# A change to a kernel

A Trainium2 kernel in raw Bass. Each change is traced through the code before it is run; then its result is given, and at the end why.

## The inputs

From the reference program:

~~~python
kernel_name = 'mk_recurrent_d2_jaxref_r8_53f242'
~~~

The reference program's inputs, by name, type and shape:

~~~text
L0_attn_x: float32 [8, 512, 128]
L0_attn_Wq: float32 [2, 128, 128]
L0_attn_Wk: float32 [128, 128]
L0_attn_Wv: float32 [128, 128]
L0_attn_Wo: float32 [128, 256]
L0_ffn_router_w: float32 [8, 128]
L0_ffn_w1_w: float32 [8, 512, 128]
L0_ffn_w1_b: float32 [8, 512]
L0_ffn_w2_w: float32 [8, 128, 512]
L0_ffn_w2_b: float32 [8, 128]
L0_ffn_wg_w: float32 [8, 512, 128]
L0_ffn_wg_b: float32 [8, 512]
L1_attn_conv_w: float32 [128, 7]
L1_attn_norm1_w: float32 [128]
L1_attn_norm2_w: float32 [128]
L1_attn_Wdecay: float32 [128, 128]
L1_attn_bdecay: float32 [128]
L1_attn_Wgate: float32 [128, 128]
L1_attn_bgate: float32 [128]
L1_attn_state_scale: float32 []
L1_attn_Wk: float32 [128, 32]
L1_attn_M: float32 [32, 32]
L1_attn_Wmem: float32 [32, 128]
L1_attn_mem_scale: float32 []
L1_attn_Wc: float32 [384, 128]
L1_attn_bc: float32 [128]
L1_attn_Wup: float32 [128, 512]
L1_attn_Wg: float32 [128, 512]
L1_attn_Wdown: float32 [512, 128]
L1_ffn_weight: float32 [128, 128]
L1_ffn_aux_weight1: float32 [128, 128]
L1_ffn_aux_weight2: float32 [128, 128]
L1_ffn_bias: float32 [128]
~~~

## The kernel

This version passes the check below. Parts that the changes do not touch are left out, as marked.

~~~python
from contextlib import ExitStack
import numpy as np
import concourse.bass as bass
from concourse import mybir
F32 = mybir.dt.float32
BF16 = mybir.dt.bfloat16
U32 = mybir.dt.uint32
I32 = mybir.dt.int32
ALU = mybir.AluOpType
ACT = mybir.ActivationFunctionType
AX = mybir.AxisListType
P = 128
NSEQ, SEQ = 8, 512
TPS = SEQ // P
NT = NSEQ * TPS
E, F = 8, 512
FC = F // P
TAPS = 7
PAD = TAPS - 1
SLOT_TILES = 2 * NT + E - 1
SLOTS = SLOT_TILES * P
ROW = P + 2
FILL = 9
TOKENS = NT * P
LN_EPS, RMS_EPS = 1e-5, 1e-6
# ... lines 26 to 33 left out
SCAT_BURST = 4
C_ROUNDS = (SLOT_TILES - WBUFS) // WBUFS
def stores(u):
# ... lines 37 to 43 stand in the diff
C_PAD = C_TAG + 4 * NT
C_EXN = C_PAD + FILL
C_ALL = C_EXN + E
BELOW = -3.0e38
ULP_IS_P = P * 2.0 ** 23
V_N1, V_N2, V_BDEC, V_BGATE, V_BC, V_BF, V_CONV, V_ALL = 0, 1, 2, 3, 4, 5, 6, 6 + TAPS
def build(nc, t, out):
    ctx = ExitStack()
    with ctx:
        def sb(name, shape, dt=F32):
            return ctx.enter_context(nc.sbuf_tensor(name, shape, dt))
        def sem(name):
            return ctx.enter_context(nc.semaphore(name))
        X = sb("X", [P, NT, P])
        XR = sb("XR", [P, NT, ROW])
        XN = XR[:, :, 0:P]
        XNT = sb("XNT", [P, NT * P])
        SA = sb("SA", [P, NT, P])
        WGE = sb("WGE", [P, E, F])
        WB = WGE[:, 0:WBUFS, :]
        WU = WGE[:, WBUFS:WBUFS + 2, :]
        W1E = sb("W1E", [P, E, F])
        W2E = sb("W2E", [P, E, FC, P])
        SPARE = sb("SPARE", [P, E, F])
        BGT = sb("BGT", [P, E, FC])
# ... lines 69 to 71 left out
        VEC = sb("VEC", [P, V_ALL])
        WQK = sb("WQK", [P, 3, P])
        ROUT = sb("ROUT", [P, E])
        VO = sb("VO", [P, 3, P])
        CVO = sb("CVO", [P, 2, P])
        YO = [sb(f"YO{u}", [P, P]) for u in range(2)]
        ROPE = sb("ROPE", [P, 4, SEQ])
        W3 = sb("W3", [P, 8, P])
        WMT = sb("WMT", [P, 32])
        MWK = sb("MWK", [32, 32 + P])
        WUP = sb("WUP", [P, F])
# ... lines 83 to 89 stand in the diff
        GF = sb("GF", [P, P])
        CHN = sb("CHN", [P, 3, P])
        HB = sb("HB", [P, 2])
        BFC = sb("BFC", [P, 3, P], BF16)
        ONB = sb("ONB", [P, P], BF16)
        HALF = sb("HALF", [P, NT])
        MEAN = sb("MEAN", [P, 1])
# ... lines 97 to 99 left out
        RSTD = sb("RSTD", [P, NT])
# ... lines 101 to 104 left out
        TEXP = sb("TEXP", [P, SLOT_TILES], I32)
# ... lines 106 to 151 left out
        QT, U = [None, None], [None, None]
# ... lines 153 to 159 left out
        PR = [rb.take(SEQ) for _ in range(2)]
        PT = [rb.take(SEQ) for _ in range(2)]
        O0 = [rb.take(P) for _ in range(4)]
        NM = rb.take(NS)
        DEN = rb.take(NS)
# ... lines 165 to 167 left out
        XT = [rc.take(P) for _ in range(2)]
        ZB = [rc.take(FC, P) for _ in range(2)]
        HT = [rc.take(FC, P) for _ in range(2)]
        free = [w[:, e, :] for w in (WGE, SPARE) for e in range(E)]
        def take():
            return free.pop(0)
# ... lines 174 to 178 left out
        SQR = take()
        H2 = take()
        G1 = take()
        OF = take()
        LOC = take()
        CLP = take()
# ... lines 185 to 190 stand in the diff
        SSE, RS = (small[:, (16 + n) * TPS:(17 + n) * TPS] for n in range(2))
        NMR1 = small[:, 24 * TPS:25 * TPS]
# ... lines 193 to 198 stand in the diff
        R1, RRMS = RV1[:, 0:TPS], RV1[:, TPS:2 * TPS]
        UU = W1E[:, 0:FC, :]
        SIL = W1E[:, FC:FC + 2, :]
        HP1 = W2E[:].rearrange("p e c d -> p (e c d)")[:, 0:PAD + SEQ]
        CUM = W2E[:].rearrange("p e c d -> p (e c d)")[:, 2 * SEQ:3 * SEQ + 1]
        Y0 = XR[:].rearrange("p n d -> p (n d)")[:, 0:NT * P].rearrange("p (n d) -> p n d", d=P)
        Y1 = XNT[:].rearrange("p (n d) -> p n d", d=P)
        B = [ctx.enter_context(nc.psum_tensor(f"bank{i}", [P, 512], F32)) for i in range(8)]
# ... lines 207 to 263 left out
        c_wu = sem("c_wu")
# ... lines 265 to 274 left out
        w_t1, w_c1, w_t2, w_c2, w_t3, w_c3, w_f1, w_d1, w_f2, w_ready = (
            sem(n) for n in ("w_t1", "w_c1", "w_t2", "w_c2", "w_t3", "w_c3", "w_f1", "w_d1", "w_f2", "w_ready"))
        w_am = sem("w_am")
# ... lines 278 to 280 left out
        d_mo, d_g0, d_sg, d_x1, d_mv, d_r, d_xn, d_tr, d_xnt, d_ht = (
            sem(n) for n in ("d_mo", "d_g0", "d_sg", "d_x1", "d_mv", "d_r", "d_xn", "d_tr", "d_xnt", "d_ht"))
        d_dg, d_td, d_tg, d_cum, d_w, d_v, d_sta, d_comb, d_taps, d_mix, d_sq, d_ss, d_sse, d_rs, d_bc, d_h2 = (
            sem(n) for n in ("d_dg", "d_td", "d_tg", "d_cum", "d_w", "d_v", "d_sta", "d_comb", "d_taps", "d_mix",
# ... lines 285 to 289 left out
        d_xp, d_ve, d_vv, d_r1, d_hs, d_trh, d_da, d_gp, d_u1 = (
            sem(n) for n in ("d_xp", "d_ve", "d_vv", "d_r1", "d_hs", "d_trh", "d_da", "d_gp", "d_u1"))
        d_th = sem("d_th")
        d_loc0 = sem("d_loc0")
        d_loc = sem("d_loc")
        d_rr, d_dg0 = sem("d_rr"), sem("d_dg0")
        d_dec = sem("d_dec")
        d_zero = sem("d_zero")
        d_act = sem("d_act")
# ... lines 299 to 305 stand in the diff
        slots_x_t = slots_x.rearrange("(j p) d -> p j d", p=P)
        slots_x_b = slots_x.rearrange("(n r) d -> r n d", r=BLK)
        rows_y_t = rows_y[0:2 * TOKENS, :].rearrange("(k n p) d -> p k n d", k=2, p=P)
        @block.sync
        def _(sp):
            for b in range(NSEQ):
                sp.dma_start(X[:, b * TPS:(b + 1) * TPS, :], x_in[b]).then_inc(ld_x[b], 16)
# ... lines 313 to 315 left out
            for name, dst, count in (("wqk", WQK, ld_attn), ("vo", VO, ld_attn), ("rope", ROPE, ld_attn),
                                     ("vec", VEC, ld_l1), ("w3", W3, ld_l1), ("wmt", WMT, ld_l1)):
# ... lines 318 to 321 left out
            def stage(b, u):
                sp.dma_start(XB[:, u, :], XNT[:, bass.ds(b * SEQ, SEQ)]).then_inc(xb_ld[u], 16)
            sp.wait_ge(zero_set, 2)
            for n in range(8):
                first, end = FILL * n, min(FILL * (n + 1), SLOT_TILES)
                sp.dma_start(slots_x[first * P:end * P, :].rearrange("(p j) d -> p j d", p=P),
                             ZERO[:, 0:end - first, :]).then_inc(zero_out, 16)
# ... lines 329 to 395 left out
        def _(pool):
# ... lines 397 to 418 left out
            pool.tensor_tensor(GATE[1], DIF, GATE[0], ALU.mult).then_inc(r_gate1, 1)
# ... lines 420 to 424 left out
            def send_rows(k, group):
                for n in range(group * SCAT_BURST, (group + 1) * SCAT_BURST):
                    pool.indirect_dma_start(
                        out=slots_x, out_offset=bass.IndirectOffsetOnAxis(ap=SLOT[:, k, n:n + 1], axis=0),
# ... lines 429 to 436 left out
            for group in range(0, NT // SCAT_BURST, 2):
# ... lines 438 to 445 left out
                landed()
                pool.wait_ge(tagged, group + 3)
                send_rows(1, group + 1)
# ... lines 449 to 456 stand in the diff
            def c_send(j, q):
                pool.wait_ge(c_yo, j + 1)
                pool.indirect_dma_start(
                    out=rows_y, out_offset=bass.IndirectOffsetOnAxis(ap=DST[:, j:j + 1], axis=0),
                    in_=YO[q % 2][:], in_offset=None).then_inc(c_st[q % 2], 16)
            rows_of(0, TAGS_FIRST, 1)
            rows_of(TAGS_FIRST, SLOT_TILES, 2)
            pool.wait_ge(dst_set, 2)
            for j in range(SLOT_TILES):
                c_send(j, j % WBUFS)
            pool.wait_ge(c_y, SLOT_TILES)
            def front(b):
                tiles = slice(b * TPS, (b + 1) * TPS)
                pool.wait_ge(d_g0, b + 1)
                pool.tensor_tensor(Y0[:, tiles, :], Y0[:, tiles, :], SA[:, tiles, :], ALU.mult).then_inc(d_sg, 1)
            def add_x(b):
                tiles = slice(b * TPS, (b + 1) * TPS)
                pool.wait_ge(d_sg, b + 1)
# ... lines 475 to 486 stand in the diff
                pool.wait_ge(d_gp, b + 1)
                pool.wait_ge(d_ht, b + 1)
                pool.tensor_tensor(GTE, GTE, HP1[:, PAD:], ALU.mult).then_inc(d_u1, 1)
            def update(b):
                pool.wait_ge(d_w, b + 1)
                pool.wait_ge(d_u1, b + 1)
                pool.tensor_tensor(GTE, GTE, CLP, ALU.mult).then_inc(d_v, 1)
            def gate_out(b):
                pool.wait_ge(d_s, b + 1)
                pool.wait_ge(d_fg, b + 1)
                pool.tensor_tensor(OF, OF, G1, ALU.mult).then_inc(d_of, 1)
            def rms(b):
                pool.wait_ge(d_sse, b + 1)
                pool.tensor_tensor(RS, SSE, HALF[:, 0:TPS], ALU.pow).then_inc(d_rs, 1)
            def both(b):
                tiles = slice(b * TPS, (b + 1) * TPS)
                pool.wait_ge(d_gat[b], 16 * 2)
                pool.tensor_tensor(Y0[:, tiles, :], Y0[:, tiles, :], Y1[:, tiles, :], ALU.add).then_inc(d_mo, 1)
            pool.memset(CUM[:, 0:1], 1.0).then_inc(d_zero, 1)
            pool.memset(HP1[:, 0:PAD], 0.0).then_inc(d_zero, 1)
            pool.memset(ZERO1, 0.0).then_inc(d_zero, 1)
# ... lines 508 to 536 stand in the diff
            pe.wait_ge(one_set, 1)
            def keep_warm(bank, times):
                for _ in range(times):
                    pe.matmul(B[bank][:].rearrange("p (a b) -> p a b", b=P), ONB[:],
                              ONB[:, None, :].broadcast_to([P, 4, P]), start=True, stop=True)
            keep_warm(0, WARM_UP)
            pe.wait_ge(ld_const, 16 * N_CONST)
            def router(b):
                pe.wait_ge(a_xnt, b + 1)
                for i in range(TPS):
                    n = b * TPS + i
                    m = n % (NT // 2) * E
                    mm = pe.matmul(B[6 + 2 * b // NSEQ][:, m:m + E], XNT[:, n * P:(n + 1) * P], ROUT[:],
                                   start=True, stop=True)
                mm.then_inc(a_lg, 1)
            def transposes(b):
# ... lines 553 to 556 left out
                for i in range(TPS):
                    mm = pe.transpose(B[4 + b % 2][:, i * P:(i + 1) * P], XN[:, b * TPS + i, :], ident)
                mm.then_inc(a_tr, 1)
            def value_output():
                pe.wait_ge(ld_attn, 16 * N_ATTN)
                for h in range(2):
                    mm = pe.matmul(B[2][:, h * P:(h + 1) * P], VO[:, 0, :], VO[:, 1 + h, :], start=True, stop=True)
                mm.then_inc(vo_done, 1)
            def project(b, u, part):
# ... lines 566 to 572 left out
                free = 4 * b + {0: 0, 1: 0, 2: 1, 3: 2}[part]
# ... lines 574 to 577 left out
                if part < 3:
                    mm = pe.matmul(B[part % 2][:], WQK[:, part, :], xt, start=True, stop=True)
                else:
                    for i in (2, 3, 0, 1):
                        if i == 0:
                            pe.wait_ge(proj_free, 4 * b + 3)
                        mm = pe.matmul(B[i // 2][:, (i % 2) * 2 * P:(i % 2 + 1) * 2 * P], xt[:, i * P:(i + 1) * P],
# ... lines 585 to 599 left out
            def turn(b, k):
# ... lines 601 to 610 left out
                for j in range(i + 1):
                    mm = pe.transpose(B[4 + k % 2][:, j * P:(j + 1) * P], PR[k % 2][:, j * P:(j + 1) * P], ident)
                mm.then_inc(t_done, 1)
            def weigh(b, u, k):
# ... lines 615 to 628 left out
                for j in range(i + 1):
                    mm = pe.matmul(reg, PT[k % 2][:, j * P:(j + 1) * P], U[u][:, j, h * P:(h + 1) * P],
# ... lines 631 to 698 left out
            def c_gate(j, u, q):
# ... lines 700 to 703 left out
                for c in range(FC):
                    mm = pe.matmul(B[1 + u][:, c * P:(c + 1) * P], WB[:, q, c * P:(c + 1) * P], XT[u],
                                   start=True, stop=True)
                mm.then_inc(c_g, 1)
            def c_up(j, u, q):
# ... lines 709 to 711 left out
                for c in range(FC):
                    mm = pe.matmul(B[3 + u][:, c * P:(c + 1) * P], WU[:, u, c * P:(c + 1) * P], XT[u],
                                   start=True, stop=True)
                mm.then_inc(c_h, 1)
            def c_down(j, u, e):
# ... lines 717 to 719 left out
                for c in range(FC):
                    mm = pe.matmul(B[5 + u][:, 0:P], HT[u][:, c, :], W2E[:, bass.ds(e, 1), c, :], start=(c == 0),
# ... lines 722 to 742 left out
            pe.reg_load(e_down, TEXP[0:1, SLOT_TILES - 1:SLOT_TILES])
            c_down(SLOT_TILES - 1, (SLOT_TILES - 1) % 2, pe.snap(e_down, min_val=0, max_val=E - 1))
            def d_turn_scaled(b):
# ... lines 746 to 750 left out
                for i in range(TPS):
                    mm = pe.transpose(B[1][:, i * P:(i + 1) * P], HS1[:, i, :], ident)
                mm.then_inc(d_trh, 1)
            def d_turn(b):
                pe.wait_ge(d_xn, b + 1)
                if not (isinstance(b, int) and b == 0):
                    pe.wait_ge(d_xnt, b)
                for i in range(TPS):
                    mm = pe.transpose(B[0][:, i * P:(i + 1) * P], XN1[:, i, :], ident)
                mm.then_inc(d_tr, 1)
            def d_gates(b):
                pe.wait_ge(d_ht, b + 1)
                if not (isinstance(b, int) and b == 0):
                    pe.wait_ge(d_td, b)
# ... lines 765 to 778 stand in the diff
            def d_state(b):
                pe.wait_ge(d_sta, b + 1)
                pe.matmul(B[4][:], WST[:], STA, start=False, stop=True).then_inc(d_comb, 1)
# ... lines 782 to 786 left out
            def d_squares(b):
# ... lines 788 to 790 left out
                for i in range(TPS):
                    mm = pe.matmul(B[7][:, i:i + 1], SQR[:, i * P:(i + 1) * P], MEAN[:], start=True, stop=True)
                mm.then_inc(d_ss, 1)
            def d_roots(b):
                pe.wait_ge(d_rs, b + 1)
                for i in range(TPS):
                    mm = pe.transpose(B[7][:, i * P:(i + 1) * P], RS[:, i:i + 1].broadcast_to([P, P]), ident)
                mm.then_inc(d_bc, 1)
            def d_up(b, c, last=False):
# ... lines 800 to 804 left out
                elif c == 1:
# ... lines 806 to 813 left out
                elif c > 1:
# ... lines 815 to 817 left out
            def d_down(b, c):
                pe.wait_ge(d_uu, FC * b + (c + 1))
                mm = pe.matmul(B[7][:], WDN[:, c, :], UU[:, c, :], start=(c == 0), stop=(c == FC - 1))
                if c == FC - 1:
                    mm.then_inc(d_dn, 1)
            def d_back(b):
                pe.wait_ge(d_of, b + 1)
                pe.wait_ge(d_sil, FC * b + FC)
                for i in range(TPS):
# ... lines 827 to 833 stand in the diff
                d_ffn1(b)
                if not first:
                    d_back(b - 1)
                d_squares(b)
                if not last:
                    d_gates(b + 1)
                d_roots(b)
                if not last:
                    d_turn(b + 1)
                    d_conv(b + 1)
                d_up(b, 0)
                d_up(b, 1, last)
                d_up(b, 2)
                d_down(b, 0)
                d_up(b, 3)
                d_down(b, 1)
                d_down(b, 2)
                d_down(b, 3)
            pe.wait_ge(c_ht, SLOT_TILES)
            attend(NB, NB % 2, first=True, last=True)
            finish(NB)
            pe.wait_ge(ld_up, 16 * N_UP)
            pe.wait_ge(w_ready, 3)
            pe.wait_ge(prep, 3)
            pe.wait_ge(exp_done, NS * NSEQ)
            keep_warm(3, 8)
            pe.wait_ge(pt_done, NS * NSEQ)
            pe.wait_ge(o_done, TPS * NSEQ)
# ... lines 862 to 870 stand in the diff
            d_step(NSEQ - 1, last=True)
            d_back(NSEQ - 1)
        @block.vector
        def _(dve):
# ... lines 875 to 879 left out
            def stats(b):
                dve.wait_ge(ld_x[b], 16)
                for n in range(b * TPS, (b + 1) * TPS):
                    s = dve.bn_stats(ST[:, n, :], X[:, n, :])
                link(s)
                for n in range(b * TPS, (b + 1) * TPS):
                    s = dve.bn_aggr(MV[:, n, :], ST[:, n, :])
# ... lines 887 to 889 left out
                dve.tensor_scalar(VE[:, tiles], MV[:, tiles, 1], LN_EPS, None, ALU.add).then_inc(a_ve, 1)
            def spread(b):
                tiles = slice(b * TPS, (b + 1) * TPS)
                dve.wait_ge(a_rstd, b + 1)
                dve.scalar_tensor_tensor(out=NMR[:, tiles], in0=MV[:, tiles, 0], scalar=-1.0, in1=RSTD[:, tiles],
                                         op0=ALU.mult, op1=ALU.mult).then_inc(a_nmr, 1)
# ... lines 896 to 1098 left out
            for j in range((C_ROUNDS + 1) * WBUFS, SLOT_TILES):
                c_step(j, j % WBUFS, last=j == SLOT_TILES - 1)
            c_out(SLOT_TILES - 1, (SLOT_TILES - 1) % WBUFS, dve.snap(e_last, min_val=0, max_val=E - 1))
            own[0] = 0
            def tiles(b):
                return bass.ds(b * TPS, TPS)
            def d_early_gate(b):
                dve.wait_ge(d_th, b + 1)
                y = Y0[:, tiles(b), :]
                dve.scalar_tensor_tensor(out=y, in0=SIL[:, b, :].rearrange("p (i d) -> p i d", d=P), scalar=1.0, in1=y,
                                         op0=ALU.add, op1=ALU.mult).then_inc(d_g0, 1)
            def d_first_both():
                dve.wait_ge(d_gat[0], 16 * 2)
                dve.tensor_tensor(Y0[:, 0:TPS, :], Y0[:, 0:TPS, :], Y1[:, 0:TPS, :], ALU.add).then_inc(d_mo, 1)
            def d_first_product():
                dve.wait_ge(d_mo, 1)
                dve.tensor_tensor(SA[:, 0:TPS, :], Y0[:, 0:TPS, :], SA[:, 0:TPS, :], ALU.mult).then_inc(d_sg, 1)
            def d_first_gate():
                dve.wait_ge(d_th, 1)
                dve.wait_ge(d_sg, 1)
                dve.scalar_tensor_tensor(out=Y0[:, 0:TPS, :], in0=SIL[:, 0, :].rearrange("p (i d) -> p i d", d=P),
                                         scalar=1.0, in1=SA[:, 0:TPS, :], op0=ALU.add, op1=ALU.mult).then_inc(d_g0, 1)
                dve.wait_ge(d_g0, 1)
                d_add_x(0)
# ... lines 1123 to 1131 stand in the diff
                dve.tensor_tensor(GTE, GTE, HP1[:, PAD:], ALU.mult).then_inc(d_u1, 1)
            def d_first_update():
                dve.wait_ge(d_u1, 1)
                dve.wait_ge(d_w, 1)
                dve.tensor_tensor(GTE, GTE, CLP, ALU.mult).then_inc(d_v, 1)
            def d_add_x(b):
                dve.wait_ge(d_sg, b + 1)
                dve.scalar_tensor_tensor(out=X[:, tiles(b), :], in0=Y0[:, tiles(b), :], scalar=0.5,
                                         in1=X[:, tiles(b), :], op0=ALU.mult, op1=ALU.add).then_inc(d_x1, 1)
                dve.wait_ge(d_zero, 4)
                dve.wait_ge(d_x1, b + 1)
            def d_stats(b):
# ... lines 1144 to 1184 stand in the diff
                both = [P, 2, TPS]
                dve.scalar_tensor_tensor(out=NMR2, in0=MV1[:, None, :, 0].broadcast_to(both), scalar=-1.0,
                                         in1=RV1.rearrange("p (k i) -> p k i", k=2), op0=ALU.mult, op1=ALU.mult
                                         ).then_inc(d_nmr, 1)
            def d_decay(b):
                dve.wait_ge(d_da, b + 1)
                dve.scalar_tensor_tensor(out=DEC, in0=DEC, scalar=DECAY_LO, in1=HIGH.broadcast_to([P, SEQ]), op0=ALU.max,
                                         op1=ALU.min).then_inc(d_dec, 1)
            def d_cumulate(b):
                dve.wait_ge(d_dec, b + 1)
                dve.tensor_tensor_scan(CUM[:, 1:], DEC, ZERO1, 1.0, ALU.mult, ALU.add).then_inc(d_cum, 1)
            def d_floor(b):
# ... lines 1197 to 1199 left out
                dve.tensor_scalar(CLP, CUM[:, 0:SEQ], 1.0 / CUM_FLOOR, 1.0, ALU.mult, ALU.min).then_inc(d_w, 1)
            def d_scan(b):
# ... lines 1202 to 1204 left out
                dve.tensor_tensor_scan(STA, GTE, DEC, 0.0, ALU.add, ALU.mult).then_inc(d_sta, 1)
            def d_mixed(b):
# ... lines 1207 to 1210 left out
                dve.scalar_tensor_tensor(out=MIX, in0=B[4][:], scalar=VEC[:, V_BC:V_BC + 1], in1=XNT1, op0=ALU.add,
                                         op1=ALU.add).then_inc(d_mix, 1)
            def d_meansq(b):
                dve.wait_ge(d_ss, b + 1)
                if not (isinstance(b, int) and b == 0):
# ... lines 1216 to 1226 stand in the diff
                dve.wait_ge(d_bc, b + 1)
                dve.wait_ge(d_mix, b + 1)
                dve.scalar_tensor_tensor(out=H2, in0=B[7][:], scalar=VEC[:, V_N2:V_N2 + 1], in1=MIX, op0=ALU.mult,
                                         op1=ALU.mult).then_inc(d_h2, 1)
            def d_gated(b, c):
# ... lines 1232 to 1234 left out
                dve.tensor_tensor(UU[:, c, :], B[6 - 3 * (c % 2)][:], SIL[:, c % 2, :], ALU.mult).then_inc(d_uu, 1)
            def d_sum(b):
# ... lines 1237 to 1239 left out
                dve.tensor_tensor(OF, B[7][:], MIX, ALU.add).then_inc(d_s, 1)
            def d_add(b):
                dve.wait_ge(d_ot, b + 1)
                dve.tensor_tensor(X[:, tiles(b), :], X[:, tiles(b), :], B[5][:].rearrange("p (i d) -> p i d", d=P),
                                  ALU.add).then_inc(d_out, 1)
            def d_step(b, first=False, front=True, last=False):
# ... lines 1246 to 1252 stand in the diff
                if not last:
# ... lines 1254 to 1280 stand in the diff
                d_gated(b, 3)
                if not last:
                    d_scan(b + 1)
                d_sum(b)
            dve.wait_ge(c_gelu, FC * SLOT_TILES)
# ... lines 1286 to 1307 stand in the diff
            d_step(NSEQ - 2, front=False)
            d_step(NSEQ - 1, front=False, last=True)
            d_add(NSEQ - 1)
        @block.scalar
        def _(act):
            act.wait_ge(one_set, 1)
            act.activation(MEAN[:], ONB[:, 0:1], ACT.Copy, scale=1.0 / P).then_inc(prep, 1)
            def normalise(b):
                act.wait_ge(ld_x[b], 16)
                act.wait_ge(a_nmr, b + 1)
                for n in range(b * TPS + 1, (b + 1) * TPS):
                    s = act.activation(XN[:, n, :], X[:, n, :], ACT.Identity, bias=NMR[:, n:n + 1],
                                       scale=RSTD[:, n:n + 1])
                s.then_inc(a_xn2, 1)
            def transposed(b):
                act.wait_ge(a_tr, b + 1)
                act.activation(XNT[:, b * SEQ:(b + 1) * SEQ], B[4 + b % 2][:], ACT.Copy).then_inc(a_xnt, 1)
            def composite(step):
                if step == 0:
# ... lines 1327 to 1329 left out
                    act.activation(CHN[0:32, 0, :], B[3][0:32, 0:P], ACT.Copy).then_inc(w_c1, 1)
                    act.activation(CHN[:, 2, :], B[3][:, 3 * P:4 * P], ACT.Copy).then_inc(w_d1, 1)
                if step == 1:
                    act.wait_ge(w_t2, 1)
                    act.wait_ge(w_f2, 1)
                    act.activation(CHN[0:32, 1, :], B[3][0:32, P:2 * P], ACT.Copy).then_inc(w_c2, 1)
                    act.activation(GF[:], B[3][:, 0:P], ACT.Copy).then_inc(w_gf, 1)
                if step == 2:
                    act.wait_ge(w_t3, 1)
                    act.activation(CHN[:, 0, :], B[3][:, 2 * P:3 * P], ACT.Copy, scale=SCL[:, 1:2]).then_inc(w_c3, 1)
# ... lines 1340 to 1356 left out
            def exponent(b, k):
# ... lines 1358 to 1362 left out
                act.activation(PR[k % 2][:, 0:(i + 1) * P], B[2 + k % 2][:, 0:(i + 1) * P], ACT.Exp,
                               bias=NM[:, k:k + 1], accum_out=DEN[:, k:k + 1]).then_inc(exp_done, 1)
# ... lines 1365 to 1372 left out
            def head0(b, c):
# ... lines 1374 to 1378 left out
                act.activation(O0[c], reg, ACT.Copy, scale=RD[:, k:k + 1]).then_inc(o0_done, 1)
            def values(b, u):
                act.wait_ge(proj_full, 4 * b + 4)
                act.activation(U[u][:, 0:2, :], B[0][:].rearrange("p (i d) -> p i d", i=2), ACT.Copy)
                act.activation(U[u][:, 2:4, :], B[1][:].rearrange("p (i d) -> p i d", i=2), ACT.Copy
                               ).then_inc(proj_free, 1)
            def attend(b, u, first=False, last=False):
                for k in range(NS):
# ... lines 1387 to 1390 left out
                    if k == 0 and not first:
# ... lines 1392 to 1397 left out
                    if not (first and k == 0):
                        turned(b if k else b - 1, (k - 1) % NS)
                    if isinstance(b, int) and b == 0 and k == 1:
                        act.wait_ge(r_cnt, 1)
                        act.activation(TOTS[:, :, 1:], B[7][:, NT * E:2 * NT * E].rearrange("p (n e) -> p e n", e=E),
                                       ACT.Copy)
# ... lines 1404 to 1411 stand in the diff
                        if k == 4:
                            d_tanh(0)
                        if k == 6:
# ... lines 1415 to 1422 left out
            attend(0, 0, first=True)
            with act.Fori(0, NB // 2) as i:
                attend(i * 2 + 1, 1)
                attend(i * 2 + 2, 0)
            act.wait_ge(w_ready, 3)
            finish(NB - 1)
            def c_up_weights(j, u, e):
                if not (isinstance(j, int) and j < 2):
                    act.wait_ge(c_h, j - 1)
                act.activation(WU[:, u:u + 1, :], SPARE[:, bass.ds(e, 1), :], ACT.Copy).then_inc(c_wu, 1)
            def c_gelu_of(j, u, e):
# ... lines 1434 to 1436 left out
                for c in range(FC):
                    act.activation(ZB[u][:, c, :], B[1 + u][:, c * P:(c + 1) * P], ACT.Gelu,
                                   bias=BGT[:, bass.ds(e, 1), c]).then_inc(c_gelu, 1)
            e_next, e_this = (act.alloc_register(f"act_expert_{n}") for n in ("next", "this"))
            def c_step(j, q, last=False):
                e = act.snap(e_this, min_val=0, max_val=E - 1)
                if not last:
                    act.reg_load(e_next, TEXP[0:1, bass.ds(j + 1, 1)])
# ... lines 1445 to 1456 left out
            with act.Fori(1, C_ROUNDS) as i:
                for q in range(WBUFS):
                    c_step(i * WBUFS + q, q)
# ... lines 1460 to 1466 stand in the diff
            def d_tanh(b):
                act.wait_ge(d_mo, b + 1)
                act.activation(SIL[:, b, :], Y0[:, b * TPS:(b + 1) * TPS, :].rearrange("p i d -> p (i d)"), ACT.Tanh,
                               scale=0.5).then_inc(d_th, 1)
            def d_turned(b):
                act.wait_ge(d_trh, b + 1)
                if not (isinstance(b, int) and b == 0):
                    act.wait_ge(d_taps, b)
                    act.wait_ge(d_dg, b)
                    act.wait_ge(d_u1, b)
# ... lines 1477 to 1484 stand in the diff
                if not (isinstance(b, int) and b == 0):
                    act.wait_ge(d_f1, b)
                    act.wait_ge(d_mix, b)
                act.activation(XNT1, B[0][:], ACT.Copy).then_inc(d_xnt, 1)
            def d_decay_affine(b):
                act.wait_ge(d_td, b + 1)
                act.activation(DEC, DEC, ACT.Copy, bias=0.5, scale=0.5).then_inc(d_da, 1)
            def d_gate_tanh(b):
                act.wait_ge(d_dg, b + 1)
                if not (isinstance(b, int) and b == 0):
                    act.wait_ge(d_sta, b)
                act.activation(GTE, B[3][:], ACT.Tanh, bias=HB[:, 1:2], scale=0.5).then_inc(d_tg, 1)
            def d_gate_affine(b):
                act.wait_ge(d_tg, b + 1)
                act.activation(GTE, GTE, ACT.Copy, bias=1.0).then_inc(d_gp, 1)
            def d_decay_tanh(b):
                act.wait_ge(d_dg0, b + 1)
                if not (isinstance(b, int) and b == 0):
                    act.wait_ge(d_sta, b)
                act.activation(DEC, B[2][:], ACT.Tanh, bias=HB[:, 0:1], scale=0.5).then_inc(d_td, 1)
            def d_gates(b):
                d_gate_tanh(b)
# ... lines 1507 to 1521 stand in the diff
                s.then_inc(d_hs, 1)
            def d_square(b):
                act.wait_ge(d_mix, b + 1)
# ... lines 1525 to 1527 left out
            def d_gate1(b):
# ... lines 1529 to 1531 left out
                act.activation(G1, B[6][:], ACT.Tanh, bias=VEC[:, V_BF:V_BF + 1]).then_inc(d_act, 1)
# ... lines 1533 to 1541 left out
            def d_step(b, first=False, more=True, front=True, last=False):
                d_square(b)
                if not last:
# ... lines 1545 to 1584 stand in the diff
def _rope_tables():
    theta = (np.float32(10000.0) ** (np.float32(-2.0) * np.arange(0, P, 2, dtype=np.float32) / np.float32(P)))
    ang = np.arange(SEQ, dtype=np.float32)[None, :] * np.tile(theta.astype(np.float32), 2)[:, None]
    sign = np.where(np.arange(P) < P // 2, 1.0, -1.0).astype(np.float32)[:, None]
    cos, sin = np.cos(ang), np.sin(ang) * sign
    scale = np.float32(P ** -0.5)
    return np.ascontiguousarray(np.stack([cos, sin, cos * scale, sin * scale], axis=1).astype(np.float32))
def _constants():
# ... lines 1593 to 1598 left out
    c[:, C_TILE:C_TILE + SLOT_TILES] = P * np.arange(SLOT_TILES)
# ... lines 1600 to 1647 left out
~~~

## The check

Each version is built for the chip and then run in the instruction-level simulator with its race detector on. The run must end, and the outputs must be finite and agree with the reference within bounds. A version can fail by a data race, a semaphore race, a deadlock, NaN or inf, wrong values, a read of memory that it has not written, or a refusal by the build. The simulator fills memory that was never written with NaN and refuses most reads of bytes that still belong to an earlier tile.

## Change 1, to the kernel above

~~~diff
--- before.py
+++ after.py
@@ -37,7 +37,7 @@
     return (SLOT_TILES + 1 - u) // 2
 NB = NSEQ - 1
 LOCAL = 6
-LOCAL0 = 4
+KEPT = 4
 COMBINE_AFTER = {2: 0, 3: 1, 6: 2, 7: 3}
 C_ID, C_MASK, C_LOW, C_RESET, C_TILE = 0, 128, 256, 384, 384 + E * (NT + 1)
 C_TAG = C_TILE + SLOT_TILES
@@ -83,7 +83,7 @@
         WGT = sb("WGT", [P, F])
         WDN = sb("WDN", [P, FC, P])
         SCL = sb("SCL", [P, 2])
-        TAPW = sb("TAPW", [P, TAPS - LOCAL0, P])
+        TAPW = sb("TAPW", [P, TAPS - KEPT, P])
         XG = [sb(f"XG{u}", [P, 2 * P]) for u in range(2)]
         YB = [sb(f"YB{u}", [P, P]) for u in range(2)]
         WST = sb("WST", [P, P])
@@ -185,6 +185,7 @@
         ZERO1 = take()
         XN1 = take().rearrange("p (i d) -> p i d", i=TPS)
         HS1 = take().rearrange("p (i d) -> p i d", i=TPS)
+        TAPX = free[-1].rearrange("p (j d) -> p j d", j=KEPT)
         small = take()
         MV1 = small[:, 0:2 * TPS].rearrange("p (i s) -> p i s", s=2)
         ST1 = small[:, 8 * TPS:14 * TPS].rearrange("p (i s) -> p i s", s=6)
@@ -193,6 +194,9 @@
         NMRS = small[:, 25 * TPS:26 * TPS]
         NMR2 = small[:, 24 * TPS:26 * TPS].rearrange("p (k i) -> p k i", k=2)
         HIGH = small[:, 26 * TPS:26 * TPS + 1]
+        MV0 = small[:, 28 * TPS:30 * TPS].rearrange("p (i s) -> p i s", s=2)
+        VV0, RV0 = small[:, 30 * TPS:32 * TPS], small[:, 32 * TPS:34 * TPS]
+        NMR0 = small[:, 34 * TPS:35 * TPS]
         VV1 = small[:, 20 * TPS:22 * TPS]
         RV1 = small[:, 22 * TPS:24 * TPS]
         VLN, VRMS = VV1[:, 0:TPS], VV1[:, TPS:2 * TPS]
@@ -299,7 +303,7 @@
         d_nmr = sem("d_nmr")
         block = ctx.enter_context(nc.Block())
         def locals_done(b):
-            return LOCAL0 - 1 if isinstance(b, int) and b == 0 else (LOCAL - 1) * b + (LOCAL0 - 1)
+            return (LOCAL - 1) * b
         N_CONST, N_ATTN, N_MOE, N_L1, N_UP = 2, 3, 5, 6, 3
         x_in = t["x"].rearrange("(b i p) d -> b p i d", b=NSEQ, p=P)
         out_r = out.rearrange("(n p) d -> p n d", p=P)
@@ -449,8 +453,8 @@
                 landed()
             pool.wait_ge(scat, 16 * 2 * NT)
             pool.wait_ge(w_c3, 1)
-            pool.wait_ge(w_am, TAPS - LOCAL0)
-            pool.tensor_tensor(TAPW[:, PAD - LOCAL0, :], TAPW[:, PAD - LOCAL0, :], CHN[:, 0, :], ALU.add).then_inc(w_ready, 1)
+            pool.wait_ge(w_am, TAPS - KEPT)
+            pool.tensor_tensor(TAPW[:, PAD - KEPT, :], TAPW[:, PAD - KEPT, :], CHN[:, 0, :], ALU.add).then_inc(w_ready, 1)
             def rows_of(first, end, part):
                 pool.wait_ge(tags_ld, 16 * part)
                 pool.tensor_copy(DST[:, first:end], TAGS[:, first:end, 0]).then_inc(dst_set, 1)
@@ -475,12 +479,12 @@
                 pool.tensor_tensor(X[:, tiles, :], X[:, tiles, :], Y0[:, tiles, :], ALU.add).then_inc(d_xp, 1)
             def scales(b):
                 pool.wait_ge(d_vv, b + 1)
-                if b >= 1:
+                if b >= 2:
                     pool.wait_ge(d_xn, b)
                     pool.wait_ge(d_hs, b)
                 if b == 0:
-                    pool.tensor_tensor(RRMS, VRMS, HALF[:, 0:TPS], ALU.pow).then_inc(d_rr, 1)
-                    pool.tensor_tensor(R1, VLN, HALF[:, 0:TPS], ALU.pow).then_inc(d_r1, 1)
+                    pool.tensor_tensor(RV0[:, TPS:], VV0[:, TPS:], HALF[:, 0:TPS], ALU.pow).then_inc(d_rr, 1)
+                    pool.tensor_tensor(RV0[:, 0:TPS], VV0[:, 0:TPS], HALF[:, 0:TPS], ALU.pow).then_inc(d_r1, 1)
                     return
                 pool.tensor_tensor(RV1, VV1, HALF[:, 0:2 * TPS], ALU.pow).then_inc(d_r1, 1)
             def update_gated(b):
@@ -508,29 +512,34 @@
             pool.memset(HIGH, DECAY_HI).then_inc(d_zero, 1)
             pool.wait_ge(d_mo, 1)
             both(1)
+            pool.wait_ge(d_x1, 1)
+            both(2)
             scales(0)
             front(1)
+            pool.wait_ge(d_nmr, 1)
+            front(2)
             scales(1)
-            both(2)
             for b in range(NSEQ):
-                if b >= 1:
+                if b == 0:
+                    pool.wait_ge(d_sta, 1)
+                    add_x(2)
+                    both(3)
+                else:
                     gate_out(b - 1)
-                if b + 3 < NSEQ:
-                    both(b + 3)
-                if 1 <= b and b + 2 < NSEQ:
+                    if b + 3 < NSEQ:
+                        front(b + 3)
+                        add_x(b + 3)
+                rms(b)
+                if b + 2 < NSEQ:
                     scales(b + 2)
-                rms(b)
-                if b == 0:
-                    front(2)
-                    add_x(2)
                 if b + 1 < NSEQ:
                     update_gated(b + 1)
                     update(b + 1)
                 if b == 0:
-                    scales(2)
-                if b + 3 < NSEQ:
-                    front(b + 3)
-                    add_x(b + 3)
+                    front(3)
+                    add_x(3)
+                if b + 4 < NSEQ:
+                    both(b + 4)
             gate_out(NSEQ - 1)
         @block.tensor
         def _(pe):
@@ -765,14 +774,30 @@
                     if not (isinstance(b, int) and b == 1):
                         pe.wait_ge(d_sil, FC * (b - 1))
                         pe.wait_ge(d_uu, FC * (b - 1))
-                pe.matmul(B[3][:], W3[:, 1, :], HP1[:, PAD:], start=True, stop=True).then_inc(d_dg, 1)
-                pe.matmul(B[2][:], W3[:, 0, :], HP1[:, PAD:], start=True, stop=True).then_inc(d_dg0, 1)
+                if isinstance(b, int) and b == 1:
+                    pe.wait_ge(d_tg, b)
+                def gate():
+                    pe.matmul(B[3][:], W3[:, 1, :], HP1[:, PAD:], start=True, stop=True).then_inc(d_dg, 1)
+                def decay():
+                    pe.matmul(B[2][:], W3[:, 0, :], HP1[:, PAD:], start=True, stop=True).then_inc(d_dg0, 1)
+                if isinstance(b, int) and b == 0:
+                    decay()
+                    gate()
+                else:
+                    gate()
+                    decay()
+            def d_first_conv():
+                pe.wait_ge(w_am, TAPS)
+                for j in range(TAPS):
+                    if j == KEPT:
+                        d_turn(0)
+                    tap = TAPX[:, j, :] if j < KEPT else TAPW[:, j - KEPT, :]
+                    mm = pe.matmul(B[4][:], tap, HP1[:, j:j + SEQ], start=(j == 0), stop=False)
+                mm.then_inc(d_taps, 1)
             def d_conv(b):
-                if not (isinstance(b, int) and b == 0):
-                    pe.wait_ge(d_mix, b)
-                lo = LOCAL0 if isinstance(b, int) and b == 0 else LOCAL
-                for j in range(lo, TAPS):
-                    pe.matmul(B[4][:], TAPW[:, j - LOCAL0, :], HP1[:, j:j + SEQ], start=(j == lo), stop=False)
+                pe.wait_ge(d_mix, b)
+                for j in range(LOCAL, TAPS):
+                    pe.matmul(B[4][:], TAPW[:, j - KEPT, :], HP1[:, j:j + SEQ], start=(j == LOCAL), stop=False)
             def d_conv_end(b):
                 pe.wait_ge(d_loc, locals_done(b))
                 pe.matmul(B[4][:], W3[:, 2, :], LOC, start=False, stop=False).then_inc(d_taps, 1)
@@ -827,7 +852,8 @@
                     mm = pe.transpose(B[5][:, i * P:(i + 1) * P], OF[:, i * P:(i + 1) * P], ident)
                 mm.then_inc(d_ot, 1)
             def d_step(b, first=False, last=False):
-                d_conv_end(b)
+                if not first:
+                    d_conv_end(b)
                 d_state(b)
                 if not last:
                     d_turn_scaled(b + 1)
@@ -862,9 +888,7 @@
             d_turn_scaled(0)
             keep_warm(5, 3)
             d_gates(0)
-            d_turn(0)
-            d_conv(0)
-            keep_warm(5, 2)
+            d_first_conv()
             d_step(0, first=True)
             with pe.Fori(1, NSEQ - 1) as b:
                 d_step(b)
@@ -1123,9 +1147,14 @@
             def d_first_scaled():
                 dve.wait_ge(d_rr, 1)
                 for i in range(TPS):
-                    s = dve.tensor_scalar(HS1[:, i, :], X[:, i, :], MV1[:, i, 0:1], RRMS[:, i:i + 1],
+                    s = dve.tensor_scalar(HS1[:, i, :], X[:, i, :], MV0[:, i, 0:1], RV0[:, TPS + i:TPS + i + 1],
                                           ALU.subtract, ALU.mult)
                 s.then_inc(d_hs, 1)
+            def d_first_mean_scaled():
+                dve.wait_ge(d_mv, 1)
+                dve.wait_ge(d_r1, 1)
+                dve.scalar_tensor_tensor(out=NMR0, in0=MV0[:, :, 0], scalar=-1.0, in1=RV0[:, 0:TPS], op0=ALU.mult,
+                                         op1=ALU.mult).then_inc(d_nmr, 1)
             def d_first_gated():
                 dve.wait_ge(d_gp, 1)
                 dve.wait_ge(d_ht, 1)
@@ -1144,41 +1173,26 @@
                 for i in range(TPS):
                     s = dve.bn_stats(ST1[:, i, :], X[:, bass.ds(b * TPS + i, 1), :].rearrange("p a d -> p (a d)"))
                 s.then_inc(d_own, 1)
-            def d_aggregate(b):
+            def d_aggregate(b, mv=MV1):
                 for i in range(TPS):
-                    s = dve.bn_aggr(MV1[:, i, :], ST1[:, i, :])
+                    s = dve.bn_aggr(mv[:, i, :], ST1[:, i, :])
                 s.then_inc(d_mv, 1)
-            def d_radicands(b):
-                var = MV1[:, :, 1]
+            def d_radicands(b, mv=MV1, vv=VV1):
+                var = mv[:, :, 1]
                 dve.wait_ge(d_mv, b + 1)
-                dve.scalar_tensor_tensor(out=VLN, in0=var, scalar=LN_EPS, in1=var, op0=ALU.add, op1=ALU.max
+                dve.scalar_tensor_tensor(out=vv[:, 0:TPS], in0=var, scalar=LN_EPS, in1=var, op0=ALU.add, op1=ALU.max
                                          ).then_inc(d_ve, 1)
                 dve.wait_ge(d_ve, b + 1)
-                dve.scalar_tensor_tensor(out=VRMS, in0=VLN, scalar=RMS_EPS, in1=var, op0=ALU.mult, op1=ALU.add
-                                         ).then_inc(d_vv, 1)
+                dve.scalar_tensor_tensor(out=vv[:, TPS:], in0=vv[:, 0:TPS], scalar=RMS_EPS, in1=var, op0=ALU.mult,
+                                         op1=ALU.add).then_inc(d_vv, 1)
             def d_stats_settled(b):
                 if not (isinstance(b, int) and b == 0):
                     dve.wait_ge(d_r1, b)
                 dve.wait_ge(d_own, b + 1)
-            def d_front2(b):
-                d_add_x(b)
-                d_stats(b)
-                d_stats_settled(b)
-                d_aggregate(b)
-                d_radicands(b)
             def d_later_stats(b):
                 dve.wait_ge(d_xp, b - 1)
                 d_stats(b)
                 d_stats_settled(b)
-            def d_front3(b):
-                dve.wait_ge(d_mv, b + 1)
-                dve.wait_ge(d_r1, b + 1)
-                if not (isinstance(b, int) and b == 0):
-                    dve.wait_ge(d_tr, b)
-                for i in range(TPS):
-                    x = X[:, bass.ds(b * TPS + i, 1), :].rearrange("p a d -> p (a d)")
-                    s = dve.tensor_scalar(XN1[:, i, :], x, MV1[:, i, 0:1], R1[:, i:i + 1], ALU.subtract, ALU.mult)
-                s.then_inc(d_xn, 1)
             def d_mean_scaled(b):
                 dve.wait_ge(d_mv, b + 1)
                 dve.wait_ge(d_r1, b + 1)
@@ -1216,11 +1230,9 @@
                     dve.wait_ge(d_rs, b)
                 dve.tensor_scalar(SSE, B[7][:, 0:TPS], RMS_EPS, None, ALU.add).then_inc(d_sse, 1)
             def d_local(b, j):
-                dve.wait_ge(d_loc0, b + 1)
-                if not (isinstance(b, int) and b == 0):
+                dve.wait_ge(d_loc0, b)
+                if not (isinstance(b, int) and b == 1 and j == 1):
                     dve.wait_ge(d_loc, locals_done(b - 1) + (j - 1))
-                elif j > 1:
-                    dve.wait_ge(d_loc, j - 1)
                 dve.scalar_tensor_tensor(out=LOC, in0=HP1[:, j:j + SEQ], scalar=VEC[:, V_CONV + j:V_CONV + j + 1],
                                          in1=LOC, op0=ALU.mult, op1=ALU.add).then_inc(d_loc, 1)
             def d_h2_of(b):
@@ -1246,7 +1258,9 @@
                 if front and not first:
                     d_later_stats(b + 2)
                 d_mixed(b)
-                if front and not first:
+                if front and first:
+                    d_later_stats(b + 2)
+                if front:
                     d_aggregate(b + 2)
                     d_radicands(b + 2)
                 d_meansq(b)
@@ -1254,27 +1268,20 @@
                     d_local(b + 1, 1)
                 if not first:
                     d_add(b - 1)
-                if front and not first:
-                    d_mean_scaled(b + 2)
                 d_h2_of(b)
                 if not last:
                     d_decay(b + 1)
                     d_cumulate(b + 1)
                 d_gated(b, 0)
+                if front:
+                    d_mean_scaled(b + 2)
                 if not last:
                     d_floor(b + 1)
-                if first:
-                    d_later_stats(b + 2)
-                    d_aggregate(b + 2)
-                    d_radicands(b + 2)
-                if not last:
                     d_local(b + 1, 2)
                 d_gated(b, 1)
                 if not last:
                     d_local(b + 1, 3)
                 d_gated(b, 2)
-                if first:
-                    d_mean_scaled(b + 2)
                 if not last:
                     d_local(b + 1, 4)
                     d_local(b + 1, 5)
@@ -1286,22 +1293,24 @@
             dve.wait_ge(c_y, SLOT_TILES)
             attend(NB, NB % 2, first=True, last=True)
             d_stats_settled(0)
-            d_aggregate(0)
-            d_radicands(0)
+            d_aggregate(0, MV0)
+            d_radicands(0, MV0, VV0)
             d_early_gate(1)
             finish(NB)
             d_first_scaled()
-            d_front3(0)
-            d_front2(1)
-            for j in range(1, LOCAL0):
-                d_local(0, j)
+            d_add_x(1)
+            d_first_mean_scaled()
+            d_stats(1)
+            d_stats_settled(1)
+            d_aggregate(1)
+            d_radicands(1)
             d_decay(0)
             d_cumulate(0)
+            d_mean_scaled(1)
             d_first_gated()
             d_floor(0)
             d_first_update()
             d_scan(0)
-            d_mean_scaled(1)
             d_step(0, first=True)
             with dve.Fori(1, NSEQ - 2) as b:
                 d_step(b)
@@ -1404,8 +1413,8 @@
                         act.activation(LOWER.rearrange("p n e -> p (n e)"), B[7][:, 0:NT * E], ACT.Copy
                                        ).then_inc(r_cnt_out, 1)
                     if isinstance(b, int) and b == 0:
-                        if k >= 4 and k - 4 + LOCAL0 < TAPS:
-                            j = k - 4 + LOCAL0
+                        if k >= 4 and k - 4 + KEPT < TAPS:
+                            j = k - 4 + KEPT
                             act.activation(TAPW[:, k - 4, :], W3[:, 2, :], ACT.Copy,
                                            scale=VEC[:, V_CONV + j:V_CONV + j + 1]).then_inc(w_am, 1)
                     if last:
@@ -1460,7 +1469,12 @@
             for j in range(C_ROUNDS * WBUFS, SLOT_TILES):
                 c_step(j, j % WBUFS, last=j == SLOT_TILES - 1)
             bring_table(ACT.Exp)
+            for j in range(KEPT):
+                act.activation(TAPX[:, j, :], W3[:, 2, :], ACT.Copy, scale=VEC[:, V_CONV + j:V_CONV + j + 1]
+                               ).then_inc(w_am, 1)
             def d_front2(b):
+                if isinstance(b, int) and b == 2:
+                    act.wait_ge(d_g0, 2)
                 act.wait_ge(d_mo, b + 1)
                 y = Y0[:, bass.ds(b * TPS, TPS), :]
                 act.activation(y, y, ACT.Silu).then_inc(d_g0, 1)
@@ -1477,8 +1491,7 @@
                 act.activation(HP1[:, PAD:], B[1][:], ACT.Copy, scale=VEC[:, V_N1:V_N1 + 1]).then_inc(d_ht, 1)
             def d_local0(b):
                 act.wait_ge(d_ht, b + 1)
-                if not (isinstance(b, int) and b == 0):
-                    act.wait_ge(d_taps, b)
+                act.wait_ge(d_taps, b)
                 act.activation(LOC, HP1[:, 0:SEQ], ACT.Copy, scale=VEC[:, V_CONV:V_CONV + 1]).then_inc(d_loc0, 1)
             def d_xturned(b):
                 act.wait_ge(d_tr, b + 1)
@@ -1507,15 +1520,25 @@
                 d_gate_affine(b)
                 d_decay_tanh(b)
                 d_decay_affine(b)
+            def d_first_normal(first, end):
+                act.wait_ge(d_nmr, 1)
+                for i in range(first, end):
+                    s = act.activation(XN1[:, i, :], X[:, i, :], ACT.Identity, bias=NMR0[:, i:i + 1],
+                                       scale=RV0[:, i:i + 1])
+                if end == TPS:
+                    s.then_inc(d_xn, 1)
             def d_normal(b):
+                if isinstance(b, int) and b == 1:
+                    act.wait_ge(d_tr, b)
                 for i in range(TPS):
                     x = X[:, bass.ds(b * TPS + i, 1), :].rearrange("p a d -> p (a d)")
                     s = act.activation(XN1[:, i, :], x, ACT.Identity, bias=NMR1[:, i:i + 1], scale=R1[:, i:i + 1])
                 s.then_inc(d_xn, 1)
             def d_scaled(b):
-                act.wait_ge(d_tr, b)
+                if not (isinstance(b, int) and b == 1):
+                    act.wait_ge(d_tr, b)
                 act.wait_ge(d_trh, b)
-                act.wait_ge(d_nmr, b)
+                act.wait_ge(d_nmr, b + 1)
                 for i in range(TPS):
                     x = X[:, bass.ds(b * TPS + i, 1), :].rearrange("p a d -> p (a d)")
                     s = act.activation(HS1[:, i, :], x, ACT.Identity, bias=NMRS[:, i:i + 1], scale=RRMS[:, i:i + 1])
@@ -1545,40 +1568,44 @@
                     d_turned(b + 1)
                     d_local0(b + 1)
                 d_gate1(b)
-                if first:
-                    d_front2(2)
                 if not last:
                     d_gates(b + 1)
                     d_xturned(b + 1)
-                if more:
-                    d_front2(b + 3)
+                if first:
+                    d_front2(3)
                 d_silu(b, 0)
                 d_gate1_silu(b)
                 d_silu(b, 1)
-                if front and not first:
+                if front:
                     d_scaled(b + 2)
                 d_silu(b, 2)
                 d_silu(b, 3)
-                if first:
-                    d_scaled(b + 2)
                 if front:
                     d_normal(b + 2)
+                if more:
+                    d_front2(b + 4)
             act.wait_ge(c_ht, SLOT_TILES)
             act.wait_ge(c_y, SLOT_TILES)
             act.wait_ge(w_ready, 3)
             attend(NB, NB % 2, first=True, last=True)
             finish(NB)
+            d_front2(2)
             act.wait_ge(d_zero, 4)
             d_turned(0)
-            d_local0(0)
-            d_gates(0)
+            d_first_normal(0, 2)
+            d_decay_tanh(0)
+            d_decay_affine(0)
+            d_gate_tanh(0)
+            d_gate_affine(0)
+            d_first_normal(2, TPS)
+            d_scaled(1)
             d_xturned(0)
-            d_scaled(1)
             d_normal(1)
             d_step(0, first=True)
-            with act.Fori(1, NSEQ - 3) as b:
+            with act.Fori(1, NSEQ - 4) as b:
                 d_step(b)
-            d_step(NSEQ - 3, more=False)
+            with act.Fori(NSEQ - 4, NSEQ - 2) as b:
+                d_step(b, more=False)
             d_step(NSEQ - 2, more=False, front=False)
             d_step(NSEQ - 1, more=False, front=False, last=True)
 _PAIRS_APART = np.concatenate([np.arange(0, P, 2), np.arange(1, P, 2)])
~~~

### Trace

1. Hunks in order.
- `LOCAL0` becomes `KEPT` = 4; `TAPW` keeps its shape.
- `TAPX = free[-1]`, not popped: `SPARE[:, 7, :]` as [P, 4, 128].
- `MV0`, `VV0`, `RV0`, `NMR0` take `small` columns 112 to 139.
- `locals_done(b)` = 5b.
- Pool: `scales` guard b >= 2, b = 0 uses `RV0`/`VV0`; schedule reordered with new waits `d_x1`, `d_nmr`, `d_sta`.
- PE: `d_gates` order for b = 0, `d_tg` wait for b = 1; new `d_first_conv` (bank 4, `w_am`, `d_taps`); `d_conv_end(0)` dropped.
- DVE: `d_first_mean_scaled` adds one `d_nmr`; `d_front2`, `d_front3`, `d_local(0, j)` removed; `d_step` reordered.
- ACT: four writes of `TAPX` on `w_am`; `d_first_normal`; `d_scaled` waits `d_nmr` b + 1; `d_front2` moved; loops split.

2. Shapes. `free` holds 8 `WGE` and 8 `SPARE` rows of 512. The printed takes number ten; those in lines 174 to 178 are left out, five lines at most, so about 15 of 16 are used and row 7 of `SPARE` is not shown to be taken. `TAPX` is 4 × 128 = 512. `NMR0` ends at column 140 of 512, above `HIGH` at 104. Both fit.

3. `TAPX` write against earlier readers. `c_up_weights` reads `SPARE[:, bass.ds(e, 1), :]` on ACT, with e up to 7, so the row `TAPX` aliases is among the possible reads. The new activations follow the last `c_step` and `bring_table(ACT.Exp)` with no printed wait of their own. Does anything order that read before the write? `c_gelu_of` for the last tile has its waits in lines 1434 to 1436, `c_up` in 709 to 711; both are left out, as is the tail of `c_step`. The printed wait `act.wait_ge(c_ht, SLOT_TILES)` comes after the `TAPX` writes, so it does not cover them. The point stays open: reader and writer share the ACT queue, which the Trainium skill (PSUM — Partial Sum Buffer) calls strict FIFO, but that is issue order only.

4. `w_am`. Attend(0) adds at k = 4, 5, 6 (j = 4, 5, 6): 3. Pool waits 3, met long before the four new ones. PE waits `TAPS` = 7, the total. `TAPW[:, 2]` is finished by pool under `w_ready`, and PE waits `w_ready` 3. `W3` and `VEC` were already read by ACT in attend(0).

5. Bank 4 for b = 0. j = 0 has `start=True`; `d_turn(0)` at j = 4 transposes into bank 0 and leaves bank 4's bits alone. `HP1` is covered by `d_gates(0)` waiting `d_ht` 1; the pad by ACT's `d_zero` 4 before `d_turned(0)`. All seven taps replace four local taps through `W3[:, 2, :]` plus three, since `TAPX[:, j]` is `W3[:, 2, :]` scaled by tap j. `d_taps` gets one increment for b = 0 here and one from `d_conv_end(b)` for b ≥ 1, so the count after b stays b + 1.

6. `d_loc`, `d_loc0`. `d_local0` now runs from b = 1, so `d_loc0` = b. `d_local(1, 1)` needs `d_loc0` 1; `d_local(1, 2)` waits 0 + 1; `d_local(2, 1)` waits 5; `d_local(7, 5)` waits 34. `d_conv_end(1)` waits 5, `d_conv_end(7)` 35. Consistent.

7. `d_nmr` is 1 after `d_first_mean_scaled`, b + 1 after `d_mean_scaled(b)`; `d_scaled(b)` waits b + 1. `d_g0`: DVE gives 1 and 2; ACT's `d_front2(2)` waits `d_g0` 2 before adding 3, then 3 inside step 0, 4 at the end of step 0, 5 to 7 in steps 1 to 3. Total 8. `d_mo`: 1 by DVE, pool `both(1)`, `both(2)`, `both(3)` at b = 0, `both(b + 4)` for b = 0 to 3: 8.

8. `d_sg` ordering. Pool `front(1)` waits `d_g0` 2; DVE's `d_first_product` precedes `d_first_gate`, which waits `d_sg` 1 before `d_g0` 1. `front(2)` follows `front(1)` and gives 3. `d_add_x(1)` waits 2, and `front(2)` is held by `d_nmr` 1, raised only after `d_add_x(1)`: the wait has one source. `add_x` runs for 2, 3, then 4 to 7 at b = 1 to 4; `d_later_stats(b)` waits `d_xp` b − 1.

9. Deadlock, prologue. ACT `d_front2(2)` needs `d_mo` 3: `both(2)` needs `d_x1` 1 from `d_add_x(0)` inside DVE's last attend, and `d_g0` 2 needs `d_th` 2 from ACT's earlier attend. `scales(0)` needs `d_vv` 1, before `d_early_gate(1)`. PE `d_turn(0)` needs `d_xn` 1, after ACT's `d_gate_affine(0)`, which needs `d_dg0` and `d_dg` from `d_gates(0)`, issued earlier. `d_xturned(0)` then gets `d_tr` 1. `d_scaled(1)` needs `d_nmr` 2: `d_mean_scaled(1)` needs `scales(1)`, after `front(2)` (`d_g0` 3, already raised) and `d_vv` 2. No cycle.

10. Deadlock, step 0. Pool waits `d_sta` 1, adds `add_x(2)`; DVE `d_later_stats(2)` takes it, `d_meansq(0)` feeds `rms(0)`. `scales(2)` needs `d_xn` 2, `d_hs` 2, from ACT's prologue. `both(3)` precedes ACT's `d_front2(3)`. `front(3)` follows `update(1)`, which needs `d_floor(1)`, after `d_mean_scaled(2)` and `scales(2)`. At b = 1, `gate_out(0)`, then `front(4)` needs `d_g0` 5 from the end of ACT step 0, which needs `both(4)`, issued at the end of pool b = 0. DVE step 1 opens with `d_later_stats(3)`, met by `add_x(3)`. At b = 4, `front(7)` needs `d_front2(7)` at the end of ACT step 3. All waits can be met.

11. `MV1`, `NMR2`, `RV1` reuse. `d_aggregate(b + 2)` overwrites `MV1`, read by `d_mean_scaled(b + 1)`; for b = 0 the wait on `d_xp` 1 follows `d_sta` 1, and DVE waited `d_gp`, `d_w` and its own later increments between. `NMR2` in `d_mean_scaled(2)` waits `d_r1` 3, and `scales(2)` waited `d_xn` 2 and `d_hs` 2, so ACT's readers are done. `scales(1)` no longer waits because b = 0 reads only `RV0`. `ST1` rewrite in `d_stats(1)` follows the `d_mv` 1 wait.

12. `HS1`, `XN1`, banks 2 and 3. `d_scaled(1)` waits `d_trh` 1; `d_normal(1)` waits `d_tr` 1. For b ≥ 2 `d_scaled` precedes `d_normal` with `d_tr` b. `d_gates(1)` waits `d_td` 1 and, since the gate tanh now comes second, `d_tg` 1. `d_first_normal(0, 2)` has no increment, but `d_xn` fires on the last of the later pair on the same queue; `RV0[:, 0:TPS]` reaches it through `d_r1` then `d_nmr`.

13. `X` tile 0 is read by `d_first_normal` and rewritten by `d_add(0)` after `d_ot` 1, far behind `d_turn(0)`. `d_xturned(0)` reads bank 0 after `d_tr` 1. `d_mixed(0)` reads `XNT1` under waits left out. Removed `d_local0(0)` and `keep_warm(5, 2)` carried no wait a later line needs: `d_local0(1)` waits `d_ht` 2 and `d_taps` 1.

14. Weighing. Counts agree, no cycle appears, the arithmetic for b = 0 is equivalent. The riskiest new access is the write to `TAPX`, aliasing `SPARE[:, 7, :]` after the `c_up_weights` reads; its read side is closed by `pe.wait_ge(w_am, TAPS)`, its write side depends on unprinted waits. No printed line shows a certain fault, so a pass is expected, with a data race the most likely alternative.

Verdict before the run: it passes the check (chance of passing: 66 in 100).

### Result

The version failed with a data race.

~~~text
RaceCondition: Single-core race (core 0)
WRITE(SPARE) without proper synchronization with prior op READ(SPARE) which is Activation instruction #550, but this WRITE is only synchronized with Activation instructions through #549.
Prior Instruction I-5536 : ACT Activation out=[dt.float32@WGE_set+2048:[[4096, 128], [1, 512]]] in=[dt.float32@SPARE_set:R[Activation_tmp_5534][[4096, 128], [1, 512]], 0, 1, 0] func=ActivationFunctionType.Copy  update:S[c_wu]++1
Current Instruction I-5602 : ACT Activation out=[dt.float32@SPARE_set+3584:[[4096, 128], [1, 128]]] in=[dt.float32@W3_set+256:[[1024, 128], [1, 128]], 0, dt.float32@VEC_set+6:[[13, 128], [1, 1]], 0] func=ActivationFunctionType.Copy  update:S[w_am]++1
~~~

## Trying a fix

Step 3 found it: I-5536 is the `c_up_weights` read of SPARE, instruction #550, and I-5602 the first `TAPX` write, synchronized only through #549. The write needs completion of that read; waiting on `c_ht` for `SLOT_TILES` before the loop likely supplies it through `c_up`.

~~~diff
--- before.py
+++ after.py
@@ -1470,4 +1470,5 @@
                 c_step(j, j % WBUFS, last=j == SLOT_TILES - 1)
             bring_table(ACT.Exp)
+            act.wait_ge(c_ht, SLOT_TILES)
             for j in range(KEPT):
                 act.activation(TAPX[:, j, :], W3[:, 2, :], ACT.Copy, scale=VEC[:, V_CONV + j:V_CONV + j + 1]
~~~

The last `c_ht` increment should follow the last `c_up`, which needs the `c_wu` copy finished, so all four writes become ordered after every SPARE read. ACT already waits for this count later, with no increment from the `TAPX` loop needed to reach it, so no deadlock is added. The chain rests on left-out waits, and a second race in the reordered steps could have been hidden; a pass is likelier. Chance of passing: 82 in 100.

The patched version passed the check.

The run confirms the cure: with `act.wait_ge(c_ht, SLOT_TILES)` before the loop, the check reports no race and no second fault. The patched version was not run on a chip. That `c_ht` stands behind the copies rested on left-out lines, as the try said. The wait is wider than the read needs: the four `TAPX` writes now start only after `c_ht` has reached `SLOT_TILES`, and every other line of the change stays.

## Why change 1 failed

The deciding rule comes from the message: between compute instructions, an overwrite needs a wait or an explicit drain behind the earlier read, even on the same engine. In the passing kernel ACT had no printed write to a spare row between the expert steps and `act.wait_ge(c_ht, SLOT_TILES)`. The change put the `TAPX` writes ahead of that wait.

Harm on a chip is not settled and not run. The Trainium skill (PSUM — Partial Sum Buffer) calls the ScalarE queue strict FIFO, and (VectorE: DVE Perf Modes) measures stale data for a same-engine read after a write, which is not the write after a read found here.

The trace in hindsight. Step 3 found the pair, noted that `act.wait_ge(c_ht, SLOT_TILES)` comes too late, and left the point open. Step 14 then went wrong: "No printed line shows a certain fault, so a pass is expected". It let unprinted waits stand for an order behind the last `SPARE` read.

The printed code pointed the other way: the read's own semaphore is `c_wu`, no wait is printed between the last `c_step` and the added `TAPX` loop, and the printed ACT waits that close the expert phase stand after the new writes. An open alias with no closing line should have decided the forecast.

Step 9 holds: on ACT `d_gate_affine(0)` is issued behind `d_decay_tanh(0)`, which waits `d_dg0`, and `d_gate_tanh(0)`, which waits `d_dg`. The counts in steps 4, 6 and 7 recount correctly.

To carry over. When a change carves a new buffer out of a row that earlier instructions read, here through a register-held index, find the wait on those readers' completion semaphore, or on one ordered behind it, ahead of the first new write, even when reader and writer share an engine, where an explicit drain serves too. If no printed wait or drain closes it, the order is not shown, and a pass should not be forecast on it.
